# Fused token-major Q/K/V projection, with replicated Q and K transposed on the tensor engine, and the reordered attention pipeline around it

A Trainium2 kernel in raw Bass, reviewed for correctness before it was run.

## The reference

~~~python
import numpy as np
import jax
import jax.numpy as jnp
def _softmax(x, axis=-1):
    return jax.nn.softmax(x, axis=axis)
def _gelu(x):
    return jax.nn.gelu(x, approximate=True)
def _silu(x):
    return jax.nn.silu(x)
def _sigmoid(x):
    return jax.nn.sigmoid(x)
def _layernorm(x, axis=-1, eps=1e-05):
    m = jnp.mean(x, axis=axis, keepdims=True)
    v = jnp.var(x, axis=axis, keepdims=True)
    return (x - m) / jnp.sqrt(v + eps)
def _scatter_add(tgt, idx, src, axis=0):
    return tgt.at[idx].add(src)
def _segment_sum(src, seg, n):
    return jax.ops.segment_sum(src, seg, n)
kernel_name = 'mk_seq_postln_d1_jaxref_r8_2f11e6'
def setup_inputs(seed: int=0):
    np.random.seed(seed)
    _w = jnp.asarray
    def _L0_attn_setup():
        import jax, jax.numpy as jnp
        import numpy as np
        EMBED = 128
        WIN = 128
        NUM_HEADS = 16
        HQ = 16
        HKV = 4
        HEAD_DIM = EMBED // NUM_HEADS
        G = HQ // HKV
        key = jax.random.key(seed)
        k = jax.random.split(key, 5)
        B, S = (1, 256)
        x = jax.random.normal(k[0], (B, S, EMBED), dtype=jnp.float32)
        Wq = jax.random.normal(k[1], (HQ * HEAD_DIM, EMBED), dtype=jnp.float32) * 0.02
        Wk = jax.random.normal(k[2], (HKV * HEAD_DIM, EMBED), dtype=jnp.float32) * 0.02
        Wv = jax.random.normal(k[3], (HKV * HEAD_DIM, EMBED), dtype=jnp.float32) * 0.02
        Wo = jax.random.normal(k[4], (EMBED, HQ * HEAD_DIM), dtype=jnp.float32) * 0.02
        return {'x': x, 'Wq': Wq, 'Wk': Wk, 'Wv': Wv, 'Wo': Wo}
    _L0_attn_in = _L0_attn_setup()
    def _L0_ffn_setup():
        import jax, jax.numpy as jnp
        import numpy as np
        TOP_K = 2
        key = jax.random.key(seed)
        ks = jax.random.split(key, 5)
        B, T, D, E, F = (2, 256, 128, 8, 256)
        scale_d = 1.0 / np.sqrt(D)
        scale_f = 1.0 / np.sqrt(F)
        return {'x': jax.random.normal(ks[0], (B, T, D), jnp.float32), 'kernel_router_DE': jax.random.normal(ks[1], (D, E), jnp.float32) * scale_d, 'kernel_gating_EDF': jax.random.normal(ks[2], (E, D, F), jnp.float32) * scale_d, 'kernel_up_EDF': jax.random.normal(ks[3], (E, D, F), jnp.float32) * scale_d, 'kernel_down_EFD': jax.random.normal(ks[4], (E, F, D), jnp.float32) * scale_f}
    _L0_ffn_in = _L0_ffn_setup()
    _d = {'L0_attn_x': _L0_attn_in['x'], 'L0_attn_Wq': _L0_attn_in['Wq'], 'L0_attn_Wk': _L0_attn_in['Wk'], 'L0_attn_Wv': _L0_attn_in['Wv'], 'L0_attn_Wo': _L0_attn_in['Wo'], 'L0_ffn_kernel_router_DE': _L0_ffn_in['kernel_router_DE'], 'L0_ffn_kernel_gating_EDF': _L0_ffn_in['kernel_gating_EDF'], 'L0_ffn_kernel_up_EDF': _L0_ffn_in['kernel_up_EDF'], 'L0_ffn_kernel_down_EFD': _L0_ffn_in['kernel_down_EFD']}
    _x0 = _d['L0_attn_x']
    _d['L0_attn_x'] = jax.random.normal(jax.random.fold_in(jax.random.key(seed), 1), (2, 2048, 128), dtype=_x0.dtype)
    del _x0
    return _d
def reference(L0_attn_x, L0_attn_Wq, L0_attn_Wk, L0_attn_Wv, L0_attn_Wo, L0_ffn_kernel_router_DE, L0_ffn_kernel_gating_EDF, L0_ffn_kernel_up_EDF, L0_ffn_kernel_down_EFD):
    def _L0_attn_ref(x, Wq, Wk, Wv, Wo):
        import jax, jax.numpy as jnp
        import numpy as np
        EMBED = 128
        WIN = 128
        NUM_HEADS = 16
        HQ = 16
        HKV = 4
        HEAD_DIM = EMBED // NUM_HEADS
        G = HQ // HKV
        B, S, _ = x.shape
        W = 2 * WIN + 1
        scale = 1.0 / np.sqrt(HEAD_DIM).astype(np.float32)
        Q = (x @ Wq.T).reshape(B, S, HKV, G, HEAD_DIM)
        K = (x @ Wk.T).reshape(B, S, HKV, HEAD_DIM)
        V = (x @ Wv.T).reshape(B, S, HKV, HEAD_DIM)
        offs = jnp.arange(W) - WIN
        idx = jnp.arange(S)[:, None] + offs[None, :]
        valid = (idx >= 0) & (idx < S)
        idxc = jnp.clip(idx, 0, S - 1)
        K_win = K[:, idxc]
        V_win = V[:, idxc]
        scores = jnp.einsum('bskgd,bswkd->bskgw', Q, K_win) * scale
        scores = jnp.where(valid[None, :, None, None, :], scores, jnp.float32(-jnp.inf))
        attn = jax.nn.softmax(scores, axis=-1)
        out = jnp.einsum('bskgw,bswkd->bskgd', attn, V_win)
        out = out.reshape(B, S, HQ * HEAD_DIM)
        return out @ Wo.T
    def _L0_ffn_ref(x, kernel_router_DE, kernel_gating_EDF, kernel_up_EDF, kernel_down_EFD):
        import jax, jax.numpy as jnp
        import numpy as np
        TOP_K = 2
        E = kernel_router_DE.shape[-1]
        x = x.astype(jnp.float32)
        router_logits_BTE = jnp.einsum('BTD,DE->BTE', x, kernel_router_DE)
        probs_BTE = jax.nn.softmax(router_logits_BTE.astype(jnp.float32), axis=-1)
        weights_BTX, indices_BTX = jax.lax.top_k(probs_BTE, TOP_K)
        norm_weights_BTX = jax.nn.softmax(weights_BTX, axis=-1)
        one_hot_BTXE = jax.nn.one_hot(indices_BTX, num_classes=E, dtype=jnp.float32)
        full_weights_BTE = jnp.sum(one_hot_BTXE * norm_weights_BTX[..., None], axis=2)
        gating_BTEF = jnp.einsum('BTD,EDF->BTEF', x, kernel_gating_EDF)
        fuse_BTEF = jax.nn.silu(gating_BTEF) * jnp.einsum('BTD,EDF->BTEF', x, kernel_up_EDF)
        down_BTED = jnp.einsum('BTEF,EFD->BTED', fuse_BTEF, kernel_down_EFD)
        out_BTD = jnp.einsum('BTED,BTE->BTD', down_BTED, full_weights_BTE)
        return out_BTD.astype(jnp.float32)
    x = L0_attn_x
    x = _layernorm(x + _L0_attn_ref(x, L0_attn_Wq, L0_attn_Wk, L0_attn_Wv, L0_attn_Wo), axis=-1)
    x = _layernorm(x + _L0_ffn_ref(x, L0_ffn_kernel_router_DE, L0_ffn_kernel_gating_EDF, L0_ffn_kernel_up_EDF, L0_ffn_kernel_down_EFD), axis=-1)
    return x
_drawn_inputs = setup_inputs
def setup_inputs(seed=0):
    import zlib
    import numpy as np
    out = dict(_drawn_inputs(seed))
    spreads = {}
    factors = {'L0_attn_Wq': 8.0, 'L0_attn_Wk': 8.0, 'L0_attn_Wv': 2.886}
    for name, (base, spread) in spreads.items():
        noise = np.random.default_rng([zlib.crc32(name.encode()), seed]).standard_normal(out[name].shape)
        drawn = base * np.exp(spread * noise) if base else spread * noise
        out[name] = jnp.asarray(drawn.astype(out[name].dtype))
    for name, factor in factors.items():
        out[name] = (out[name] * factor).astype(out[name].dtype)
    return out
~~~

## The kernel before

This version passed the check below.

Parts that the change does not touch are left out, as marked.

~~~python
from contextlib import ExitStack
import numpy as np
import concourse.bass as bass
from concourse import mybir
F32 = mybir.dt.float32
F32R = mybir.dt.float32r
BF16 = mybir.dt.bfloat16
I32 = mybir.dt.int32
ALU = mybir.AluOpType
ACT = mybir.ActivationFunctionType
AX = mybir.AxisListType
P = 128
D = 128
SEQ = 2048
NB = 2
TOK = NB * SEQ
NT = TOK // P
TPS = SEQ // P
KV, G, HD = 4, 4, 8
C = 32
CH = P // C
VW = KV * HD
QC = P
TC = CH * QC
NU = 9
SUMS = NU - 1
E, F = 8, 256
FH = F // P
SCALE = 1.0 / float(np.sqrt(np.float32(HD)))
BIG = 1e30
EPS = 1e-5
NG = NT // 4
NH = E * FH
LN_OPS = 15
LN2_OPS = 23
RT_OPS = 23
RSQRT_SEED = 0x5F3759DF
C_ID, C_FLAG, C_REV, C_MASK = 0, P, P + NT, P + NT + E
C_ONES = C_MASK + 6 * P
C_ADD = C_ONES + KV
C_END = C_ADD + 2 * VW
O_AT, DEN_AT = P, 3 * P
ONE_Q, A_LEFT, A_RIGHT, ONE_K, B_LEFT, B_RIGHT, BLOCK = 0, 1, 2, 3, 4, 5, 6
A_UNITS = [(0, 0), (0, 1), (1, 0), (2, 0), (3, 0), (1, 1), (2, 1), (3, 1), None]
def attention_moe(nc, x, xT, wq, wk, wv, wo, wr, wg, wu, wd, consts, kx_rows, blocks, out, v_scr):
    with ExitStack() as ctx:
        def sb(name, shape, dt=F32):
            return ctx.enter_context(nc.sbuf_tensor(name, shape, dt))
        def pb(name):
            return ctx.enter_context(nc.psum_tensor(name, [P, 512], F32))
        def sem(name):
            return ctx.enter_context(nc.semaphore(name))
        cst = sb("cst", [P, C_END])
        blk = sb("blk", [P, KV])
        ident = cst[:, C_ID:C_ID + P]
        mask = sb("mask", [C, 6, P], BF16)
        wq_sb = sb("wq_sb", [P, G, P])
        wk_sb = sb("wk_sb", [P, 96])
        wv_sb = sb("wv_sb", [P, KV * HD])
        wo_sb = sb("wo_sb", [P, D])
        wr_sb = sb("wr_sb", [P, E])
        xt = sb("xt", [P, 4, P])
        z = sb("z", [P, NT, D])
        x1h = sb("x1h", [P, TOK], F32R)
        x1l = sb("x1l", [P, TOK], F32R)
        q = sb("q", [P, 4, TC], F32R)
        kt = sb("kt", [96, P], F32R)
        kx = sb("kx", [P, 4, CH, KV, C], F32R)
        vn = sb("vn", [P, 2, KV * HD])
        vx = sb("vx", [P, 4, CH, VW])
        vx_e = vx[:].rearrange("p s c (v e) -> p s c v e", v=KV)
        probs = sb("probs", [P, 2, NU, TC])
        mp = sb("mp", [P, 3, CH, KV])
        nm = sb("nm", [P, CH, C])
        psums = sb("psums", [P, 2, 2, TC])
        oT = sb("oT", [P, 2 * QC])
        rden = sb("rden", [P // 2, G, 2, KV])
        att = sb("att", [P // 2, 2, G, KV, HD])
        attT = sb("attT", [P, P])
        st6 = sb("st6", [P, 4, 6])
# ... lines 81 to 83 left out
        x1T = sb("x1T", [P, TC])
        rt = sb("rt", [P, 8, 4, E])
        rs = sb("rs", [P, 12, 4])
        wt = sb("wt", [P, NT, E])
# ... lines 88 to 95 left out
        def rt_v(i):
            return rt[:, i]
        pA = [pb("pA0"), pb("pA1")]
        pB = [pb("pB0"), pb("pB1")]
        pW = pb("pW")
        pQ = pb("pQ")
        pM = pb("pM")
        pO = pb("pO")
        s_proj = sem("s_proj")
        s_cst = sem("s_cst")
        s_wts = sem("s_wts")
        s_z = sem("s_z")
        s_kxr = sem("s_kxr")
        s_zero = sem("s_zero")
        s_const = sem("s_const")
        s_raw = [sem(f"s_raw{i}") for i in range(4)]
        s_wd = sem("s_wd")
        s_hi = sem("s_hi")
        s_lo = sem("s_lo")
        xt_in = sem("xt_in")
        kv_psum = sem("kv_psum")
        q_psum = sem("q_psum")
        k_hi = sem("k_hi")
        k_lo = sem("k_lo")
        v_copied = sem("v_copied")
        q_hi = sem("q_hi")
        q_lo = sem("q_lo")
        k_spread = sem("k_spread")
        v_out = sem("v_out")
        v_in = sem("v_in")
        a_psum = sem("a_psum")
# ... lines 127 to 129 left out
        m_in_q = sem("m_in_q")
        b_psum = sem("b_psum")
        exp_done = sem("exp_done")
        pv_done = sem("pv_done")
# ... lines 134 to 164 left out
        def wait(eng, s, n):
            if not isinstance(n, int) or n > 0:
                eng.wait_ge(s, n)
        def upto(n):
            return min(n, NT) if isinstance(n, int) else n
        FIRST, LOOP0, LOOPS = -2, 6, 5
        TAIL = {0: NT, 1: NT + 1, 2: NT + 2, 6: NT + 3, 8: NT + 4, 10: NT + 5}
# ... lines 172 to 179 left out
            with eng.Fori(1, 1 + LOOPS) as it:
                for c in range(2, 6):
                    step(it * 4 + c, c % 4, it - 1 if c == 2 else None, it - 1 if c == 3 else None,
                         it - 1 if c == 4 else None, it - 1 if c == 5 else None)
            for s in range(LOOP0 + 4 * LOOPS, NT):
                one(step, s)
        block = ctx.enter_context(nc.Block())
        @block.sync
        def _(sp):
            for dst, src in ((wk_sb[:], wk), (xt[:].rearrange("p s t -> p (s t)"), xT[:, 0:4 * P]), (wv_sb[:], wv),
                             (wq_sb[:], wq)):
                sp.dma_start(dst, src).then_inc(s_proj, 16)
            sp.dma_start(cst[:], consts).then_inc(s_cst, 16)
            sp.dma_start(probs[96:P, 1, 0:4, :], kx_rows).then_inc(s_kxr, 16)
            sp.dma_start(blk[:], blocks).then_inc(s_cst, 16)
            sp.dma_start(wo_sb[:], wo).then_inc(s_wts, 16)
            sp.dma_start(wr_sb[:], wr).then_inc(s_wts, 16)
            sp.dma_start(z[:], x.rearrange("(t p) d -> p t d", p=P)).then_inc(s_z, 16)
            sp.dma_start(raw[:, 0, :], wg[:, 0:1024]).then_inc(s_raw[0], 16)
            sp.dma_start(raw[:, 1, :], wg[:, 1024:2048]).then_inc(s_raw[1], 16)
            sp.dma_start(wd_sb[:], wd).then_inc(s_wd, 16)
            sp.wait_ge(s_zero, 2)
            x_tiles = xT.rearrange("d (n t) -> d n t", t=P)
            def value(n):
                return n if isinstance(n, int) else sp.snap(sp.to_reg(n))
            def step(s, j, ln, tr, rt, ru):
                x4, v, k = s + 5, s + 1, s + 2
                x_used, x_before, at_x = value(s + 2), value(16 * (x4 - 4)), value(x4)
                v_landed, vx_used, vx_before, v_ready = value(16 * v + 16), value(v - 2), value(64 * v), value(k + 1)
                at_v, at_k = value(v), value(k)
                if has(x4) and (not isinstance(x4, int) or x4 >= 4):
                    wait(sp, q_psum, x_used)
                    wait(sp, xt_in, x_before)
                    sp.dma_start(xt[:, (j + 1) % 4, :], x_tiles[:, bass.ds(at_x, 1), :].rearrange(
                        "d o t -> d (o t)")).then_inc(xt_in, 16)
                if has(v):
                    wait(sp, v_out, v_landed)
                    wait(sp, pv_done, vx_used)
                    wait(sp, v_in, vx_before)
                    for h in range(KV):
                        sp.dma_start(
                            vx_e[h * C:(h + 1) * C, (j + 1) % 4, :, h, 0:HD],
                            v_scr[bass.ds(at_v, 1)].rearrange("o (c k) e -> k (o c) e", k=C)[:, :, h * HD:(h + 1) * HD],
                        ).then_inc(v_in, 16)
                if has(k):
                    wait(sp, v_copied, v_ready)
                    sp.dma_start(v_scr[bass.ds(at_k, 1)].rearrange("o t e -> t (o e)"),
                                 vn[:, j % 2, :]).then_inc(v_out, 16)
                if isinstance(s, int) and s in (0, 1):
                    sp.wait_ge(s_lo, s + 1)
                    sp.dma_start(raw[:, s, :], wu[:, s * 1024:(s + 1) * 1024]).then_inc(s_raw[2 + s], 16)
            steps(sp, step)
            with sp.Fori(0, NG) as b:
                sp.wait_ge(ln2_ops, b * LN2_OPS + LN2_OPS)
                sp.dma_start(out.rearrange("(t p) d -> p t d", p=P)[:, bass.ds(b * 4, 4), :],
                             z[:, bass.ds(b * 4, 4), :]).then_inc(s_out, 16)
            sp.wait_ge(s_out, 16 * NG)
        @block.gpsimd
        def _(pool):
            pool.memset(kx[:].bitcast(F32), 0.0).then_inc(s_zero, 1)
            pool.memset(vx[:], 0.0).then_inc(s_zero, 1)
            pool.memset(nm[:], 0.0).then_inc(s_zero, 1)
            def step(s, j, ln, tr, rt, ru):
                if has(s):
                    sums = psums[:, j % 2]
                    for n in range(SUMS):
                        last = n == SUMS - 1
                        if n == 0:
                            wait(pool, den_psum, s - 1)
                        if n >= 2:
                            wait(pool, sum_ops, SUMS * s + n - (0 if last else 1))
                        if not last:
                            u = 2 * n + 1 if n < 2 else n + 2
                            wait(pool, exp_done, NU * s + u + 1)
                        if last:
                            a, b = sums[:, 0], sums[:, 1]
                        elif n < 2:
                            a, b = probs[:, j % 2, u - 1], probs[:, j % 2, u]
                        else:
                            a, b = sums[:, n % 2], probs[:, j % 2, u]
                        pool.tensor_tensor(sums[:, 0 if last else n % 2], a, b, ALU.add).then_inc(sum_ops, 1)
                if isinstance(s, int) and 0 <= s < 4:
                    hi, lo = ((gh, gl), (uh, ul))[s // 2]
                    cols = slice((s % 2) * 1024, (s % 2 + 1) * 1024)
                    pool.wait_ge(s_hi, s + 1)
                    pool.tensor_tensor(lo[:, cols], raw[:, s % 2, :], hi[:, cols].bitcast(F32),
                                       ALU.subtract).then_inc(s_lo, 1)
                if tr is not None:
                    wait(pool, ln_ops, tr * LN_OPS + LN_OPS)
                    pool.tensor_copy(z[:, bass.ds(tr * 4, 4), :], x1s[:]).then_inc(x1_kept, 1)
            steps(pool, step)
            for s in TAIL.values():
                one(step, s)
        @block.tensor
        def _(pe):
            kx_cols = kx[:].rearrange("p s c v k -> p (s c v k)")
            def scores_a(a, j, u):
                pa = pA[(j + 1 + u) % 2]
                qs = (j + 1) % 4
                if u == 0:
                    wait(pe, q_lo, a + 1)
                    wait(pe, k_spread, a + 1)
                if u == 5:
                    wait(pe, k_spread, upto(a + 2))
                wait(pe, a_max, NU * a + u - 1)
                def keys(qc, i, i1, at, start):
                    while i < i1:
# ... lines 287 to 305 left out
                else:
                    qc, half = A_UNITS[u]
                    mm = keys(qc, qc + 4 * half, qc + 4 * half + 4, 0, True)
                    if half == 0:
                        mm = pe.matmul(pa[:, 0:QC], mask[:, ONE_Q, :], mask[:, A_LEFT, :],
                                       start=False, stop=True, skip_group_check=True)
                mm.then_inc(a_psum, 1)
            def scores_b(s, j, u):
                bank = pB[(j + u) % 2]
                if u == 0:
                    wait(pe, m_in_q, s + 1)
                wait(pe, exp_done, NU * s + u - 1)
                def keys(i, qa, qb):
                    return pe.matmul(bank[:, qa * QC:qb * QC],
# ... lines 320 to 328 left out
                if u == NU - 1:
                    mm = pe.matmul(bank[:, 0:QC], mask[:, ONE_K, :], mask[:, B_RIGHT, :],
                                   start=False, stop=True, skip_group_check=True)
                mm.then_inc(b_psum, 1)
            PV = [[(0, 0, 1, 0)] + [(u, 0, 2, u) for u in (1, 3, 5, 7)],
                  [(0, 1, 2, NU)] + [(u, 0, 2, u) for u in (2, 4, 6, 8)],
                  [(2, 2, 3, 2), (0, 2, 4, NU)] + [(u, 2, 4, u) for u in (3, 5, 7)],
                  [(2, 3, 4, 2 + NU), (1, 2, 4, 1 + NU)] + [(u, 2, 4, u) for u in (4, 6, 8)]]
            ROUNDS = len(PV[0])
            def values(p, j, n):
                if n == 0:
                    wait(pe, exp_done, NU * p + NU)
                    v_tiles = upto(p + 2)
                    wait(pe, v_in, v_tiles * 64)
                    wait(pe, oT_done, p)
                for i, share in enumerate(PV):
                    u, qa, qb, c = share[n]
                    q0 = 2 * (i // 2)
                    mm = pe.matmul(pO[i * VW:(i + 1) * VW, (qa - q0) * QC:(qb - q0) * QC],
                                   vx[:, (j - 2 + c // CH) % 4, c % CH, :],
                                   probs[:, (j - 1) % 2, u, qa * QC:qb * QC],
                                   start=(n == 0), stop=(n == ROUNDS - 1), skip_group_check=True)
                if n == ROUNDS - 1:
                    mm.then_inc(pv_done, 1)
            VALUES_AT, SUMS_AT = (0, 2, 3, 7, 8), 4
            def step(s, j, ln, tr, rt, ru):
                k = s + 2
                if isinstance(s, int) and s == FIRST + 1:
                    pe.wait_ge(s_const, 2)
                if isinstance(s, int) and s == 2:
                    pe.wait_ge(s_wts, 16 * 2)
                if isinstance(s, int) and s == FIRST:
                    pe.wait_ge(s_proj, 16 * 4)
                if has(k):
                    xk = xt[:, (j + 2) % 4, :]
                    if not isinstance(k, int) or k >= 4:
                        wait(pe, xt_in, 16 * (k - 3))
                    wait(pe, v_copied, k)
                    wait(pe, z_done, s - 2)
                    wait(pe, attT_done, s - 2)
                    pe.matmul(pW[0:96, 0:P], wk_sb[:], xk, start=True, stop=True, skip_group_check=True)
                    pe.matmul(pW[:, P:P + KV * HD], xk, wv_sb[:], start=True, stop=True,
                              skip_group_check=True).then_inc(kv_psum, 1)
                    wait(pe, q_lo, k)
                    if rt is not None:
                        wait(pe, x1T_done, rt + 1)
                for g in range(G):
                    if has(k):
                        mm = pe.matmul(pQ[:, g * P:(g + 1) * P], wq_sb[:, g, :], xk, start=True, stop=True,
                                       skip_group_check=True)
                    if has(s) and g == 1:
                        wait(pe, nm_done, s + 1)
                        wait(pe, m_in_q, s)
                        wait(pe, den_done, s - 1)
                        if rt is not None:
                            wait(pe, rt_ops, rt * RT_OPS + 2)
                        pe.transpose(pM[:, 0:QC], nm[:].rearrange("p c v -> p (c v)"), ident).then_inc(m_psum, 1)
                if has(k):
                    mm.then_inc(q_psum, 1)
                w = s - 2
                for u in range(NU):
                    if has(w) and u == 4:
                        wait(pe, att_done, w + 1)
                        wait(pe, v_copied, upto(k + 1))
                    if has(s + 1):
                        scores_a(s + 1, j, u)
                    if has(s - 1) and u in VALUES_AT:
                        values(s - 1, j, VALUES_AT.index(u))
                    if has(s):
                        scores_b(s, j, u)
                    if has(w) and u == 4:
                        for half in range(2):
                            mm = pe.transpose(pW[:, 256 + half * 64:320 + half * 64],
                                              att[:, half].rearrange("p g v d -> p (g v d)"), ident[0:64, 0:64])
                        mm.then_inc(attT_psum, 1)
                    if has(s - 1) and u == SUMS_AT:
                        wait(pe, sum_ops, SUMS * s)
                        wait(pe, att_done, s - 1)
                        for n in range(2 * G):
                            g, half = n // 2, n % 2
                            mm = pe.matmul(pM[0:64, DEN_AT + n * KV:DEN_AT + (n + 1) * KV],
                                           psums[:, (j - 1) % 2, 0, half * 2 * QC + g:(half + 1) * 2 * QC:G],
                                           cst[:, C_ONES:C_ONES + KV], start=True, stop=True, skip_group_check=True)
                        mm.then_inc(den_psum, 1)
                    if has(w) and u == 1:
                        wait(pe, oT_done, w + 1)
                        wait(pe, m_in_q, upto(s + 1))
                        wait(pe, den_done, w + 1)
                        if rt is not None:
                            wait(pe, rt_ops, rt * RT_OPS + 2)
                        for g in range(G):
                            mm = pe.matmul(pM[0:64, O_AT + g * 64:O_AT + (g + 1) * 64], oT[:, g::G],
                                           cst[:, C_ADD:C_ADD + 64], start=True, stop=True, skip_group_check=True)
                        mm.then_inc(o_psum, 1)
                    if has(w) and u == 6:
                        wait(pe, attT_done, w + 1)
                        pe.matmul(pW[:, 384:512], attT[:], wo_sb[:], start=True, stop=True,
                                  skip_group_check=True).then_inc(y_psum, 1)
                    if tr is not None and u == 3:
                        wait(pe, ln_ops, tr * LN_OPS + LN_OPS)
                        wait(pe, q_lo, upto(s + 3))
                        for t in range(4):
                            mm = pe.transpose(pQ[:, t * P:(t + 1) * P], x1s[:, t, :], ident)
                        mm.then_inc(x1T_psum, 1)
                    if tr is not None and u == 7:
                        wait(pe, x1T_done, tr + 1)
                        wait(pe, m_in_q, upto(s + 1))
                        wait(pe, den_done, upto(s))
                        for t in range(4):
                            mm = pe.matmul(pM[:, t * E:(t + 1) * E], x1T[:, t * P:(t + 1) * P], wr_sb[:],
                                           start=True, stop=True, skip_group_check=True)
                        mm.then_inc(lg_psum, 1)
            steps(pe, step)
            pe.wait_ge(s_lo, 4)
            pe.wait_ge(s_wd, 16)
            pe.wait_ge(a_max, NU * NT)
            pe.wait_ge(exp_done, NU * NT)
            def gate_up(b, n):
                cols = slice(n * P, (n + 1) * P)
# ... lines 448 to 456 left out
            def down(b, e):
# ... lines 458 to 462 left out
                for t in range(4):
                    for f in range(FH):
                        n = FH * e + f
                        mm = pe.matmul(bank[:, t * P:(t + 1) * P], hid[:, n % 4, t * P:(t + 1) * P],
                                       wd_sb[:, n, :], start=(f == 0), stop=(f == FH - 1), skip_group_check=True)
                mm.then_inc(d_psum, 1)
            def experts(b, before):
                wait(pe, x1l_done, b + 1)
                for n in range(NH):
                    if before is None and n in TAIL:
                        one(step, TAIL[n])
                    gate_up(b, n)
                    if n % 2 and n >= 3:
                        down(b, (n - 3) // 2)
                    if n == 1 and before is not None:
                        down(before, E - 1)
            experts(0, None)
            with pe.Fori(1, NG) as b:
                experts(b, b - 1)
            down(NG - 1, E - 1)
        @block.scalar
        def _(act):
            act.wait_ge(s_cst, 16 * 2)
            act.copy(mask[:].rearrange("p a b -> p (a b)"), cst[0:C, C_MASK:C_ONES]).then_inc(s_const, 1)
            def step(s, j, ln, tr, rt, ru):
                k, w = s + 2, s - 2
                if has(w):
                    wait(act, pv_done, w + 1)
                    wait(act, o_psum, w)
                    act.copy(oT[:], pO[:, 0:2 * QC]).then_inc(oT_done, 1)
                if has(k):
                    wait(act, kv_psum, k + 1)
                    wait(act, k_spread, k)
                    act.activation(kt[:], pW[0:96, 0:P], ACT.Copy).then_inc(k_hi, 1)
                if has(s):
                    wait(act, m_psum, s + 1)
                    for qc in range(CH):
                        mc = act.activation(q[96:96 + KV, j, qc * QC:(qc + 1) * QC], pM[qc * C:qc * C + KV, 0:QC],
                                            ACT.Copy)
                    mc.then_inc(m_in_q, 1)
                if has(k):
                    wait(act, q_psum, k + 1)
                    wait(act, b_psum, NU * (k - 3))
                    act.activation(q[:, (j + 2) % 4, :].rearrange("p (t g) -> p g t", g=G),
                                   pQ[:].rearrange("p (g t) -> p g t", g=G), ACT.Identity,
                                   bias=cst[:, bass.ds(k + C_FLAG, 1)], scale=SCALE).then_inc(q_hi, 1)
                for u in range(NU):
                    if has(s):
                        wait(act, b_psum, NU * s + u + 1)
                        if u == 0:
                            wait(act, pv_done, s - 1)
                        act.activation(probs[:, j % 2, u, :], pB[(j + u) % 2][:], ACT.Exp).then_inc(exp_done, 1)
                    if has(k) and u == 1:
                        wait(act, k_lo, k + 1)
                        wait(act, b_psum, NU * (k - 2))
                        for v in range(KV):
                            spread = act.activation(kx[0:96, (j + 2) % 4, :, v, :],
                                                    kt[:].bitcast(F32).rearrange("p (c k) -> p c k", c=CH),
                                                    ACT.Copy, scale=blk[0:96, v:v + 1])
                        spread.then_inc(k_spread, 1)
                    if has(w) and u == 4:
                        wait(act, attT_psum, w + 1)
                        wait(act, y_psum, w)
                        act.copy(attT[:], pW[:, 256:384]).then_inc(attT_done, 1)
                    if isinstance(s, int) and 0 <= s < 4 and u == 4:
                        hi = (gh, uh)[s // 2]
                        act.wait_ge(s_raw[s], 16)
                        act.copy(hi[:, (s % 2) * 1024:(s % 2 + 1) * 1024], raw[:, s % 2, :]).then_inc(s_hi, 1)
                    if tr is not None and u == 3:
                        wait(act, x1T_psum, tr + 1)
                        wait(act, lg_psum, tr)
                        wait(act, x1l_done, tr)
                        act.copy(x1T[:], pQ[:]).then_inc(x1T_done, 1)
                        wait(act, x1T_done, tr + 1)
                        act.copy(x1h[:, bass.ds(tr * TC, TC)], x1T[:]).then_inc(x1h_done, 1)
                    if rt is not None and u == 0:
                        wait(act, rt_ops, rt * RT_OPS + 2)
                        act.activation(rt_v(1), rt_v(0), ACT.Exp).then_inc(rt_exp, 1)
                    if ru is not None and u == 4:
# ... lines 542 to 555 left out
        def _(dve):
            def rsqrt_op(n, var, sem_inc):
# ... lines 558 to 569 left out
                op.then_inc(sem_inc, 1)
            def normalise(dst, t, i, sem_inc):
                dve.tensor_scalar(dst, tile(t), mv[:, i, 0:1], nw[:, 1, i:i + 1], ALU.subtract,
                                  ALU.mult).then_inc(sem_inc, 1)
# ... lines 574 to 588 left out
            def rt_op(g, n):
# ... lines 590 to 599 left out
                wait(dve, rt_ops, g * RT_OPS + n)
                def largest(dst, src):
                    return dve.tensor_reduce(dst, src, AX.X, ALU.max)
                if n == 0:
# ... lines 604 to 634 left out
                elif n == 16:
                    op = dve.tensor_tensor(dm, m2, m1, ALU.subtract)
                elif n == 17:
                    op = dve.tensor_scalar(den, e2, 1.0, None, ALU.add)
# ... lines 639 to 643 left out
                    op = dve.tensor_tensor(one1, one1, each(w1), ALU.mult)
                elif n == 21:
                    op = dve.tensor_tensor(one2, one2, each(w2), ALU.mult)
                else:
                    op = dve.tensor_tensor(wt[:, bass.ds(g * 4, 4), :], one1, one2, ALU.add)
                op.then_inc(rt_ops, 1)
            LN_AT = ((0, 1), (2, 3), (4, 5), (6, 7), (8,), (9,), (10,), (11,), (12,))
            RT_AT = ((2,), (3,), (4,), (5,), (6,), (7, 8), (9,), (10, 11), (12,))
            RU_AT = ((13,), (14,), (15,), (16,), (), (17,), (18, 19), (20, 21), (22,))
            dve.wait_ge(s_zero, 3)
            dve.wait_ge(s_kxr, 16)
            dve.tensor_copy(kx[96:P].rearrange("p s c v k -> p (s c v k)"),
                            probs[96:P, 1, 0:4, :].rearrange("p a b -> p (a b)")).then_inc(s_const, 1)
            def step(s, j, ln, tr, rt, ru):
                k, a, w = s + 2, s + 1, s - 2
                if isinstance(s, int) and s == 2:
                    dve.wait_ge(s_z, 16)
                if has(k):
                    wait(dve, k_hi, k + 1)
                    dve.tensor_tensor(kt[64:96, :], pW[64:96, 0:P], kt[64:96, :].bitcast(F32),
                                      ALU.subtract).then_inc(k_lo, 1)
                    wait(dve, v_out, 16 * (k - 1))
                    dve.tensor_copy(vn[:, j % 2, :], pW[:, P:P + KV * HD]).then_inc(v_copied, 1)
                for u in range(NU):
                    if has(s - 3) and u == 0:
                        wait(dve, st_done, s - 2)
                    if has(a):
                        pa = pA[(j + 1 + u) % 2]
                        wait(dve, a_psum, NU * a + u + 1)
                        if u == 0:
                            wait(dve, nm_done, a)
                        if A_UNITS[u] is None:
                            dve.tensor_reduce(mp[:, 2], pa[:].rearrange("p (c v k) -> p c v k", c=CH, v=KV),
                                              AX.X, ALU.max).then_inc(a_max, 1)
# ... lines 678 to 681 left out
                    if has(s - 3) and u == 0:
                        dve.bn_aggr(mv[:, (j - 3) % 4, :], st6[:, (j - 3) % 4, :]).then_inc(mv_done, 1)
                    if ln is not None:
                        for n in LN_AT[u]:
                            ln_op(ln, n)
                    if tr is not None and u < 2:
                        ln_op(tr, LN_OPS - 2 + u)
                    if rt is not None:
                        for n in RT_AT[u]:
                            rt_op(rt, n)
                    if ru is not None:
                        for n in RU_AT[u]:
                            rt_op(ru, n)
                    if tr is not None and u == 5:
                        wait(dve, x1h_done, tr + 1)
                        dve.tensor_tensor(x1l[:, bass.ds(tr * TC, TC)], x1T[:],
                                          x1h[:, bass.ds(tr * TC, TC)].bitcast(F32), ALU.subtract).then_inc(x1l_done, 1)
                    if tr is not None and u == 8:
                        rt_op(tr, 0)
                        rt_op(tr, 1)
                    if has(k) and u == 1:
                        wait(dve, q_hi, k + 1)
                        ql = q[32:64, (j + 2) % 4, :].rearrange("p (t g) -> p g t", g=G)
                        dve.scalar_tensor_tensor(ql, pQ[32:64, :].rearrange("p (g t) -> p g t", g=G), SCALE,
                                                 ql.bitcast(F32), ALU.mult, ALU.subtract).then_inc(q_lo, 1)
                    if has(w) and u == 2:
                        wait(dve, o_psum, w + 1)
                        wait(dve, den_done, w + 1)
                        wait(dve, attT_psum, w)
                        dve.tensor_tensor(
                            att[:].rearrange("p h g v d -> p g h v d"),
                            pM[0:P // 2, O_AT:DEN_AT].rearrange("p (g h v d) -> p g h v d", g=G, h=2, v=KV),
                            rden[:].rearrange("p g h (v o) -> p g h v o", o=1).broadcast_to([P // 2, G, 2, KV, HD]),
                            ALU.mult).then_inc(att_done, 1)
                    if has(s - 1) and u == 5:
                        wait(dve, den_psum, s)
                        wait(dve, att_done, s - 1)
                        dve.reciprocal(rden[:].rearrange("p g h v -> p (g h v)"),
                                       pM[0:P // 2, DEN_AT:DEN_AT + 2 * G * KV]).then_inc(den_done, 1)
                    if has(w) and u == 7:
                        wait(dve, y_psum, w + 1)
                        dve.tensor_tensor(tile(w), pW[:, 384:512], tile(w), ALU.add).then_inc(z_done, 1)
                if has(w):
                    wait(dve, z_done, w + 1)
                if has(a):
                    wait(dve, a_max, NU * a + NU)
                    wait(dve, m_psum, a)
                    dve.tensor_reduce(nm[:, :, 0:KV], mp[:].rearrange("p n c v -> p c v n"), AX.X, ALU.max,
                                      negate=True).then_inc(nm_done, 1)
                if has(w):
                    dve.bn_stats(st6[:, (j - 2) % 4, :], tile(w)).then_inc(st_done, 1)
# ... lines 733 to 789 left out
def constants():
# ... lines 791 to 806 left out
    m[:, A_LEFT] = np.where(v_tok < row, -BIG, 0.0)
    m[:, A_RIGHT] = np.where(v_tok > row, -BIG, 0.0)
    m[:, ONE_K] = row == v_tok
    m[:, B_LEFT] = np.where(row < tok_g, -BIG, 0.0)
    m[:, B_RIGHT] = np.where(row > tok_g, -BIG, 0.0)
    kx_rows = np.zeros((C, 4, CH, KV, C), np.float32)
    for v in range(KV):
        kx_rows[v, :, :, v, :] = 1.0
    for slot in range(4):
        kx_rows[4 + slot, slot] = 1.0
    blocks = np.zeros((P, KV), np.float32)
    for r in range(96):
        blocks[r, (r % 32) // HD] = 1.0
    return cst, kx_rows.reshape(C, 4, TC), blocks
def kernel(L0_attn_x, L0_attn_Wq, L0_attn_Wk, L0_attn_Wv, L0_attn_Wo, L0_ffn_kernel_router_DE,
           L0_ffn_kernel_gating_EDF, L0_ffn_kernel_up_EDF, L0_ffn_kernel_down_EFD):
    from concourse import bacc
    from concourse.bass_utils import run_bass_kernel_spmd
    x = np.ascontiguousarray(L0_attn_x).reshape(TOK, D)
    w_q = np.asarray(L0_attn_Wq).reshape(KV, G, HD, D).transpose(3, 1, 0, 2).reshape(D, G, 1, KV * HD)
    wq = np.zeros((D, G, P), np.float32)
    wq[:, :, 0:96] = np.broadcast_to(w_q, (D, G, 3, KV * HD)).reshape(D, G, 96)
    w_k = np.asarray(L0_attn_Wk).T.reshape(D, 1, KV * HD)
    cst, kx_rows, blocks = constants()
    arrays = {
        "x": x,
        "xT": np.ascontiguousarray(x.T),
        "wq": wq,
        "wk": np.ascontiguousarray(np.broadcast_to(w_k, (D, 3, KV * HD)).reshape(D, 96)),
        "wv": np.ascontiguousarray(np.asarray(L0_attn_Wv).T),
        "wo": np.ascontiguousarray(np.asarray(L0_attn_Wo).reshape(D, KV, G, HD).transpose(2, 1, 3, 0).reshape(P, D)),
        "wr": np.ascontiguousarray(L0_ffn_kernel_router_DE),
        "wg": np.ascontiguousarray(np.asarray(L0_ffn_kernel_gating_EDF).transpose(1, 0, 2).reshape(D, E * F)),
        "wu": np.ascontiguousarray(np.asarray(L0_ffn_kernel_up_EDF).transpose(1, 0, 2).reshape(D, E * F)),
        "wd": np.ascontiguousarray(
            np.asarray(L0_ffn_kernel_down_EFD).reshape(E * FH, P, D).transpose(1, 0, 2)),
        "consts": cst,
        "kx_rows": kx_rows,
        "blocks": blocks,
    }
    nc = bacc.Bacc("TRN2", target_bir_lowering=False, num_devices=1)
    ins = [nc.dram_tensor(n, a.shape, mybir.dt.from_np(a.dtype), kind="ExternalInput").ap() for n, a in arrays.items()]
    out = nc.dram_tensor("out", (TOK, D), F32, kind="ExternalOutput").ap()
    v_scr = nc.dram_tensor("v_scr", (NT, P, KV * HD), F32, kind="Internal").ap()
    attention_moe(nc, *ins, out, v_scr)
    r = run_bass_kernel_spmd(nc, [arrays], core_ids=[0])
    return r.results[0]["out"].reshape(NB, SEQ, D)
~~~

## The change

Each token tile previously needed six fp32 projection matmuls: one for K with tripled weights, one for V, and four for Q with tripled, zero-padded weights. The new version does one matmul with the token tile stationary and a 192-column `w_qkv` moving, so Q, K and V land token-major in `pW`. ScalarE replicates the Q and K columns three times into `qk3`, whose fourth block stays zero, and five PE transposes rebuild the `pQ` and K layouts that the hi/lo split expects. The mask-row transpose, the K and Q evacuations and the semaphores are moved to match, and the host-side weight packing becomes simpler.

~~~diff
--- before.py
+++ after.py
@@ -29,8 +29,10 @@
 SCALE = 1.0 / float(np.sqrt(np.float32(HD)))
 BIG = 1e30
 EPS = 1e-5
 NG = NT // 4
+QKV = (G + 2) * VW
+KT_AT = QKV
 NH = E * FH
 LN_OPS = 15
 LN2_OPS = 23
 RT_OPS = 23
@@ -41,9 +43,9 @@
 C_END = C_ADD + 2 * VW
 O_AT, DEN_AT = P, 3 * P
 ONE_Q, A_LEFT, A_RIGHT, ONE_K, B_LEFT, B_RIGHT, BLOCK = 0, 1, 2, 3, 4, 5, 6
 A_UNITS = [(0, 0), (0, 1), (1, 0), (2, 0), (3, 0), (1, 1), (2, 1), (3, 1), None]
-def attention_moe(nc, x, xT, wq, wk, wv, wo, wr, wg, wu, wd, consts, kx_rows, blocks, out, v_scr):
+def attention_moe(nc, x, xT, w_qkv, wo, wr, wg, wu, wd, consts, kx_rows, blocks, out, v_scr):
     with ExitStack() as ctx:
         def sb(name, shape, dt=F32):
             return ctx.enter_context(nc.sbuf_tensor(name, shape, dt))
         def pb(name):
@@ -53,18 +55,17 @@
         cst = sb("cst", [P, C_END])
         blk = sb("blk", [P, KV])
         ident = cst[:, C_ID:C_ID + P]
         mask = sb("mask", [C, 6, P], BF16)
-        wq_sb = sb("wq_sb", [P, G, P])
-        wk_sb = sb("wk_sb", [P, 96])
-        wv_sb = sb("wv_sb", [P, KV * HD])
+        qkv_sb = sb("qkv_sb", [P, QKV])
         wo_sb = sb("wo_sb", [P, D])
         wr_sb = sb("wr_sb", [P, E])
         xt = sb("xt", [P, 4, P])
         z = sb("z", [P, NT, D])
         x1h = sb("x1h", [P, TOK], F32R)
         x1l = sb("x1l", [P, TOK], F32R)
         q = sb("q", [P, 4, TC], F32R)
+        qk3 = sb("qk3", [P, G + 1, 4, VW])
         kt = sb("kt", [96, P], F32R)
         kx = sb("kx", [P, 4, CH, KV, C], F32R)
         vn = sb("vn", [P, 2, KV * HD])
         vx = sb("vx", [P, 4, CH, VW])
@@ -112,10 +113,11 @@
         s_wd = sem("s_wd")
         s_hi = sem("s_hi")
         s_lo = sem("s_lo")
         xt_in = sem("xt_in")
-        kv_psum = sem("kv_psum")
-        q_psum = sem("q_psum")
+        qkv_psum = sem("qkv_psum")
+        qk3_done = sem("qk3_done")
+        qkT_psum = sem("qkT_psum")
         k_hi = sem("k_hi")
         k_lo = sem("k_lo")
         v_copied = sem("v_copied")
         q_hi = sem("q_hi")
@@ -185,10 +187,9 @@
                 one(step, s)
         block = ctx.enter_context(nc.Block())
         @block.sync
         def _(sp):
-            for dst, src in ((wk_sb[:], wk), (xt[:].rearrange("p s t -> p (s t)"), xT[:, 0:4 * P]), (wv_sb[:], wv),
-                             (wq_sb[:], wq)):
+            for dst, src in ((qkv_sb[:], w_qkv), (xt[:].rearrange("p s t -> p (s t)"), xT[:, 0:4 * P])):
                 sp.dma_start(dst, src).then_inc(s_proj, 16)
             sp.dma_start(cst[:], consts).then_inc(s_cst, 16)
             sp.dma_start(probs[96:P, 1, 0:4, :], kx_rows).then_inc(s_kxr, 16)
             sp.dma_start(blk[:], blocks).then_inc(s_cst, 16)
@@ -207,9 +208,9 @@
                 x_used, x_before, at_x = value(s + 2), value(16 * (x4 - 4)), value(x4)
                 v_landed, vx_used, vx_before, v_ready = value(16 * v + 16), value(v - 2), value(64 * v), value(k + 1)
                 at_v, at_k = value(v), value(k)
                 if has(x4) and (not isinstance(x4, int) or x4 >= 4):
-                    wait(sp, q_psum, x_used)
+                    wait(sp, qkv_psum, x_used)
                     wait(sp, xt_in, x_before)
                     sp.dma_start(xt[:, (j + 1) % 4, :], x_tiles[:, bass.ds(at_x, 1), :].rearrange(
                         "d o t -> d (o t)")).then_inc(xt_in, 16)
                 if has(v):
@@ -238,8 +239,9 @@
         def _(pool):
             pool.memset(kx[:].bitcast(F32), 0.0).then_inc(s_zero, 1)
             pool.memset(vx[:], 0.0).then_inc(s_zero, 1)
             pool.memset(nm[:], 0.0).then_inc(s_zero, 1)
+            pool.memset(qk3[:], 0.0).then_inc(s_zero, 1)
             def step(s, j, ln, tr, rt, ru):
                 if has(s):
                     sums = psums[:, j % 2]
                     for n in range(SUMS):
@@ -357,44 +359,45 @@
                     pe.wait_ge(s_const, 2)
                 if isinstance(s, int) and s == 2:
                     pe.wait_ge(s_wts, 16 * 2)
                 if isinstance(s, int) and s == FIRST:
-                    pe.wait_ge(s_proj, 16 * 4)
+                    pe.wait_ge(s_proj, 16 * 2)
                 if has(k):
                     xk = xt[:, (j + 2) % 4, :]
                     if not isinstance(k, int) or k >= 4:
                         wait(pe, xt_in, 16 * (k - 3))
-                    wait(pe, v_copied, k)
+                    wait(pe, k_lo, k)
                     wait(pe, z_done, s - 2)
-                    wait(pe, attT_done, s - 2)
-                    pe.matmul(pW[0:96, 0:P], wk_sb[:], xk, start=True, stop=True, skip_group_check=True)
-                    pe.matmul(pW[:, P:P + KV * HD], xk, wv_sb[:], start=True, stop=True,
-                              skip_group_check=True).then_inc(kv_psum, 1)
-                    wait(pe, q_lo, k)
-                    if rt is not None:
-                        wait(pe, x1T_done, rt + 1)
-                for g in range(G):
-                    if has(k):
-                        mm = pe.matmul(pQ[:, g * P:(g + 1) * P], wq_sb[:, g, :], xk, start=True, stop=True,
-                                       skip_group_check=True)
-                    if has(s) and g == 1:
+                    pe.matmul(pW[:, 0:QKV], xk, qkv_sb[:], start=True, stop=True,
+                              skip_group_check=True).then_inc(qkv_psum, 1)
+                w = s - 2
+                for u in range(NU):
+                    if has(w) and u == 4:
+                        wait(pe, att_done, w + 1)
+                        wait(pe, k_lo, upto(k + 1))
+                    if has(s + 1):
+                        scores_a(s + 1, j, u)
+                    if has(s) and u == 0:
                         wait(pe, nm_done, s + 1)
                         wait(pe, m_in_q, s)
                         wait(pe, den_done, s - 1)
                         if rt is not None:
                             wait(pe, rt_ops, rt * RT_OPS + 2)
                         pe.transpose(pM[:, 0:QC], nm[:].rearrange("p c v -> p (c v)"), ident).then_inc(m_psum, 1)
-                if has(k):
-                    mm.then_inc(q_psum, 1)
-                w = s - 2
-                for u in range(NU):
-                    if has(w) and u == 4:
-                        wait(pe, att_done, w + 1)
-                        wait(pe, v_copied, upto(k + 1))
-                    if has(s + 1):
-                        scores_a(s + 1, j, u)
                     if has(s - 1) and u in VALUES_AT:
                         values(s - 1, j, VALUES_AT.index(u))
+                    if has(k) and u == 0:
+                        if isinstance(k, int) and k == 0:
+                            pe.wait_ge(s_cst, 16 * 2)
+                        wait(pe, qk3_done, k + 1)
+                        wait(pe, v_copied, k + 1)
+                        wait(pe, q_lo, k)
+                        if rt is not None:
+                            wait(pe, x1T_done, rt + 1)
+                        pe.transpose(pW[:, KT_AT:KT_AT + P], qk3[:, G].rearrange("p n e -> p (n e)"), ident)
+                        for g in range(G):
+                            mm = pe.transpose(pQ[:, g * P:(g + 1) * P], qk3[:, g].rearrange("p n e -> p (n e)"), ident)
+                        mm.then_inc(qkT_psum, 1)
                     if has(s):
                         scores_b(s, j, u)
                     if has(w) and u == 4:
                         for half in range(2):
@@ -482,32 +485,37 @@
             down(NG - 1, E - 1)
         @block.scalar
         def _(act):
             act.wait_ge(s_cst, 16 * 2)
+            act.wait_ge(s_zero, 4)
             act.copy(mask[:].rearrange("p a b -> p (a b)"), cst[0:C, C_MASK:C_ONES]).then_inc(s_const, 1)
             def step(s, j, ln, tr, rt, ru):
                 k, w = s + 2, s - 2
                 if has(w):
                     wait(act, pv_done, w + 1)
                     wait(act, o_psum, w)
                     act.copy(oT[:], pO[:, 0:2 * QC]).then_inc(oT_done, 1)
                 if has(k):
-                    wait(act, kv_psum, k + 1)
-                    wait(act, k_spread, k)
-                    act.activation(kt[:], pW[0:96, 0:P], ACT.Copy).then_inc(k_hi, 1)
+                    wait(act, qkv_psum, k + 1)
+                    wait(act, qkT_psum, k)
+                    act.copy(qk3[:, :, 0:3, :], pW[:, 0:(G + 1) * VW].rearrange(
+                        "p (g o e) -> p g o e", g=G + 1, o=1).broadcast_to([P, G + 1, 3, VW])).then_inc(qk3_done, 1)
                 if has(s):
                     wait(act, m_psum, s + 1)
                     for qc in range(CH):
                         mc = act.activation(q[96:96 + KV, j, qc * QC:(qc + 1) * QC], pM[qc * C:qc * C + KV, 0:QC],
                                             ACT.Copy)
                     mc.then_inc(m_in_q, 1)
                 if has(k):
-                    wait(act, q_psum, k + 1)
-                    wait(act, b_psum, NU * (k - 3))
-                    act.activation(q[:, (j + 2) % 4, :].rearrange("p (t g) -> p g t", g=G),
-                                   pQ[:].rearrange("p (g t) -> p g t", g=G), ACT.Identity,
-                                   bias=cst[:, bass.ds(k + C_FLAG, 1)], scale=SCALE).then_inc(q_hi, 1)
+                    wait(act, qkT_psum, k + 1)
+                    wait(act, k_spread, k)
+                    act.activation(kt[:], pW[0:96, KT_AT:KT_AT + P], ACT.Copy).then_inc(k_hi, 1)
                 for u in range(NU):
+                    if has(k) and u == 1:
+                        wait(act, b_psum, NU * (k - 3))
+                        act.activation(q[:, (j + 2) % 4, :].rearrange("p (t g) -> p g t", g=G),
+                                       pQ[:].rearrange("p (g t) -> p g t", g=G), ACT.Identity,
+                                       bias=cst[:, bass.ds(k + C_FLAG, 1)], scale=SCALE).then_inc(q_hi, 1)
                     if has(s):
                         wait(act, b_psum, NU * s + u + 1)
                         if u == 0:
                             wait(act, pv_done, s - 1)
@@ -649,22 +657,20 @@
                 op.then_inc(rt_ops, 1)
             LN_AT = ((0, 1), (2, 3), (4, 5), (6, 7), (8,), (9,), (10,), (11,), (12,))
             RT_AT = ((2,), (3,), (4,), (5,), (6,), (7, 8), (9,), (10, 11), (12,))
             RU_AT = ((13,), (14,), (15,), (16,), (), (17,), (18, 19), (20, 21), (22,))
-            dve.wait_ge(s_zero, 3)
+            dve.wait_ge(s_zero, 4)
             dve.wait_ge(s_kxr, 16)
             dve.tensor_copy(kx[96:P].rearrange("p s c v k -> p (s c v k)"),
                             probs[96:P, 1, 0:4, :].rearrange("p a b -> p (a b)")).then_inc(s_const, 1)
             def step(s, j, ln, tr, rt, ru):
                 k, a, w = s + 2, s + 1, s - 2
                 if isinstance(s, int) and s == 2:
                     dve.wait_ge(s_z, 16)
                 if has(k):
-                    wait(dve, k_hi, k + 1)
-                    dve.tensor_tensor(kt[64:96, :], pW[64:96, 0:P], kt[64:96, :].bitcast(F32),
-                                      ALU.subtract).then_inc(k_lo, 1)
+                    wait(dve, qk3_done, k + 1)
                     wait(dve, v_out, 16 * (k - 1))
-                    dve.tensor_copy(vn[:, j % 2, :], pW[:, P:P + KV * HD]).then_inc(v_copied, 1)
+                    dve.tensor_copy(vn[:, j % 2, :], pW[:, (G + 1) * VW:QKV]).then_inc(v_copied, 1)
                 for u in range(NU):
                     if has(s - 3) and u == 0:
                         wait(dve, st_done, s - 2)
                     if has(a):
@@ -698,8 +704,12 @@
                                           x1h[:, bass.ds(tr * TC, TC)].bitcast(F32), ALU.subtract).then_inc(x1l_done, 1)
                     if tr is not None and u == 8:
                         rt_op(tr, 0)
                         rt_op(tr, 1)
+                    if has(k) and u == 0:
+                        wait(dve, k_hi, k + 1)
+                        dve.tensor_tensor(kt[64:96, :], pW[64:96, KT_AT:KT_AT + P], kt[64:96, :].bitcast(F32),
+                                          ALU.subtract).then_inc(k_lo, 1)
                     if has(k) and u == 1:
                         wait(dve, q_hi, k + 1)
                         ql = q[32:64, (j + 2) % 4, :].rearrange("p (t g) -> p g t", g=G)
                         dve.scalar_tensor_tensor(ql, pQ[32:64, :].rearrange("p (g t) -> p g t", g=G), SCALE,
@@ -822,19 +832,14 @@
            L0_ffn_kernel_gating_EDF, L0_ffn_kernel_up_EDF, L0_ffn_kernel_down_EFD):
     from concourse import bacc
     from concourse.bass_utils import run_bass_kernel_spmd
     x = np.ascontiguousarray(L0_attn_x).reshape(TOK, D)
-    w_q = np.asarray(L0_attn_Wq).reshape(KV, G, HD, D).transpose(3, 1, 0, 2).reshape(D, G, 1, KV * HD)
-    wq = np.zeros((D, G, P), np.float32)
-    wq[:, :, 0:96] = np.broadcast_to(w_q, (D, G, 3, KV * HD)).reshape(D, G, 96)
-    w_k = np.asarray(L0_attn_Wk).T.reshape(D, 1, KV * HD)
+    w_q = np.asarray(L0_attn_Wq).reshape(KV, G, HD, D).transpose(3, 1, 0, 2).reshape(D, P)
     cst, kx_rows, blocks = constants()
     arrays = {
         "x": x,
         "xT": np.ascontiguousarray(x.T),
-        "wq": wq,
-        "wk": np.ascontiguousarray(np.broadcast_to(w_k, (D, 3, KV * HD)).reshape(D, 96)),
-        "wv": np.ascontiguousarray(np.asarray(L0_attn_Wv).T),
+        "w_qkv": np.ascontiguousarray(np.concatenate([w_q, np.asarray(L0_attn_Wk).T, np.asarray(L0_attn_Wv).T], axis=1)),
         "wo": np.ascontiguousarray(np.asarray(L0_attn_Wo).reshape(D, KV, G, HD).transpose(2, 1, 3, 0).reshape(P, D)),
         "wr": np.ascontiguousarray(L0_ffn_kernel_router_DE),
         "wg": np.ascontiguousarray(np.asarray(L0_ffn_kernel_gating_EDF).transpose(1, 0, 2).reshape(D, E * F)),
         "wu": np.ascontiguousarray(np.asarray(L0_ffn_kernel_up_EDF).transpose(1, 0, 2).reshape(D, E * F)),
~~~

## The check

The check is the build for the chip, then a run in the instruction-level simulator with its race detector on. The run must end, and the outputs must be finite and agree with the reference within bounds. The ways it can end:

A. it passes
B. a data race: two accesses to the same memory (SBUF, PSUM or DRAM) that nothing orders, a PSUM bank conflict among them
C. a semaphore race: a wait that different increments can meet, or an increment or clear that is not ordered with a wait and can change what the wait sees
D. deadlock or hang: instructions wait on each other for ever, whether the build finds the cycle, the simulator stops, or the run times out
E. NaN or inf turns up in an output or on the way
F. wrong values: finite, but they differ from the reference by more than the check allows
G. a read of memory that was never written or still holds another tile's data, or an access out of bounds
H. the build refuses the kernel: no space, an operand or instruction that the hardware rules do not allow, or a check of the builder such as low-precision accumulation
I. the chip stops the program with an error

## The review, before the run

The place that deserves the least trust is bank `pW`. The K transpose now occupies columns 192:320, because `KT_AT = QKV = 192`. The attention transposes occupy 256:384, so 64 columns are shared, and the whole bank must also be kept free of simultaneous access.

**`pW`, step s, k = s+2, w = s-2.**
- The QKV matmul writes 0:192 after `wait(pe, k_lo, k)` and `wait(pe, z_done, s - 2)`. The first covers the previous K reads, since VectorE's `k_lo` itself waited for ScalarE's `k_hi`. The second covers the previous y read.
- The dropped `attT_done, s - 2` wait is redundant. In step s-1 the PE already waited `attT_done, w + 1` at u == 6, which is the same count.
- ScalarE reads 0:160 after `qkv_psum`. VectorE reads 160:192 only after `qk3_done`, so the two reads do not meet.
- The K transpose waits `qk3_done, k + 1` and `v_copied, k + 1`, so both reads are over. The older attT data in 256:320 was consumed before the u == 6 wait of step s-1.
- The attT transposes at u == 4 wait `k_lo, upto(k + 1)`, so the K columns have been read by both engines. In the tail `upto` gives 32, which is the total of `k_lo`.

**`pQ`.** The transposes wait `q_lo, k` and, after a router step, `x1T_done, rt + 1`. ScalarE's `q_hi` precedes VectorE's `q_lo`. The x1 transposes at u == 3 wait `q_lo, upto(s + 3)`. This is closed.

**`qk3`, a single buffer.** It is rewritten only after `wait(act, qkT_psum, k)`. That increment sits on the last of the five in-order transposes. The zero block comes from the fourth Pool memset. ScalarE waits `s_zero, 4` first, and the PE inherits that order through `qk3_done`.

**`kt`.** The write waits `k_spread, k`, so the previous spread has been read. The chain `k_hi`, `k_lo`, `k_spread` is kept.

**`xt` reuse.** Slot (s+5)%4 last held tile s+1. SP waits `qkv_psum` at s+2, and no other instruction reads `xt`.

**Deadlock.** In step s the PE issues QKV, scores_a unit 0, the mask-row transpose, the first values round, then the five transposes.
- ScalarE's `qk3` copy needs QKV and the previous `qkT_psum`. VectorE's V copy needs only that copy and an old `v_out`.
- ScalarE waits `m_psum, s + 1` before `qkT_psum, k + 1`, and the PE produces them in that order.
- `k_lo` on VectorE comes after the unit-0 reduction, whose scores the PE issues before the transposes.
- A router step at u == 0 may wait for ScalarE's exp, which follows scores_b unit 0. That needs `v_copied`, already given at VectorE's step top, and not `k_lo`.

**First step, s = -2.** The PE waits `s_proj` at 32 from two DMAs and `s_cst` at 32 before it uses `ident`. Before its first step ScalarE waits only for DMAs and memsets. Zero and negative waits are skipped by `wait`.

**Mask-row transpose.** It moved after scores_a unit 0 but keeps all its waits. `nm_done, s + 1` comes from VectorE step s-1, so nothing is circular.

**`q` slot.** `q_hi` moved to u == 1 and keeps `b_psum, NU * (k - 3)`. That covers tile k-4, the previous user of the slot.

**Layout.** The `w_q` column is g·32 + v·8 + d. Each 128-column block of `qk3` transposes to three copies plus 32 zero rows, for Q exactly the old weight layout. K is block 4, V is columns 160:192, and the argument order matches `arrays`.

**Operands and space.** The broadcast source and the `qk3[:, :, 0:3, :]` output are both [128, 5, 3, 32]. The SBUF change is +3328 − 2560 = 768 bytes per partition. Every output stays within one 2 KiB bank. There is one more semaphore than before.

**Numerics.** The fp32 products use the same contraction. fp32 PE transposes were already used for the layernorm output that feeds the router. In the attention steps `pW` and `pQ` hold no accumulation groups, so clearing written-bits there harms nothing.

What remains is the code not shown: a reference to a removed semaphore, or an SBUF budget already almost full.

Chances: A 0.89, B 0.04, C 0.01, D 0.02, E 0.005, F 0.015, G 0.005, H 0.013, I 0.002.

Forecast: A.

## The result

The version passed the check.

## An earlier try

An earlier version of this change failed with a data race:

~~~text
PsumBankConflict: PSUM bank conflict (core 0): Activation READ(pW) and the earlier DVE READ(pW) both use PSUM bank 4, partitions 0-31, and nothing orders them: the earlier instruction is DVE instruction #2 and engine Activation is only synchronized with DVE instructions through #0. Two engines may not access one 2048-byte PSUM bank within the same 32-partition quadrant at the same time, reads included and whether or not their bytes overlap (here partitions 0-127 on DVE and 0-127 on Activation): the bank is one single-ported RAM per partition and the hardware does not arbitrate. On trn2 the NEFF runs to completion and NRT reports TRAINIUM_NC_ERROR_TYPE_PSUM_COLLISION (NRT_EXEC_COMPLETED_WITH_ERR, code 1004), a colliding read can return corrupted data and a colliding Activation or DVE write is mostly dropped; measured for every pairing of a PE write, an Activation read or write and a DVE read or write in one block, clean across quadrants and across banks. Order the two with a semaphore wait, or put them on different banks. (neuron-cc's scheduler fences such pairs, in a pass concourse does not run; Tile serializes the accesses to each PSUM bank.)
[cut]
~~~

From that version to this one:

~~~diff
--- before.py
+++ after.py
@@ -480,18 +480,19 @@
                     if n == 1 and before is not None:
                         down(before, E - 1)
             experts(0, None)
             with pe.Fori(1, NG) as b:
                 experts(b, b - 1)
             down(NG - 1, E - 1)
         @block.scalar
         def _(act):
             act.wait_ge(s_cst, 16 * 2)
+            act.wait_ge(s_zero, 4)
             act.copy(mask[:].rearrange("p a b -> p (a b)"), cst[0:C, C_MASK:C_ONES]).then_inc(s_const, 1)
             def step(s, j, ln, tr, rt, ru):
                 k, w = s + 2, s - 2
                 if has(w):
                     wait(act, pv_done, w + 1)
                     wait(act, o_psum, w)
                     act.copy(oT[:], pO[:, 0:2 * QC]).then_inc(oT_done, 1)
                 if has(k):
                     wait(act, qkv_psum, k + 1)
@@ -660,19 +661,19 @@
             dve.wait_ge(s_zero, 4)
             dve.wait_ge(s_kxr, 16)
             dve.tensor_copy(kx[96:P].rearrange("p s c v k -> p (s c v k)"),
                             probs[96:P, 1, 0:4, :].rearrange("p a b -> p (a b)")).then_inc(s_const, 1)
             def step(s, j, ln, tr, rt, ru):
                 k, a, w = s + 2, s + 1, s - 2
                 if isinstance(s, int) and s == 2:
                     dve.wait_ge(s_z, 16)
                 if has(k):
-                    wait(dve, qkv_psum, k + 1)
+                    wait(dve, qk3_done, k + 1)
                     wait(dve, v_out, 16 * (k - 1))
                     dve.tensor_copy(vn[:, j % 2, :], pW[:, (G + 1) * VW:QKV]).then_inc(v_copied, 1)
                 for u in range(NU):
                     if has(s - 3) and u == 0:
                         wait(dve, st_done, s - 2)
                     if has(a):
                         pa = pA[(j + 1 + u) % 2]
                         wait(dve, a_psum, NU * a + u + 1)
                         if u == 0:
~~~

## Why

The version passed the check: the build, the simulator run with the race detector, and the comparison of values. The earlier try decides the riskiest place, which is PSUM bank `pW`.

**Two reads of one QKV result.** After the QKV matmul, ScalarE copies columns 0:160 into `qk3` and VectorE copies columns 160:192 into `vn`. The columns are disjoint but share a bank. The earlier try let both engines start on `wait(dve, qkv_psum, k + 1)` and its ScalarE twin. The detector reported `Activation READ(pW) and the earlier DVE READ(pW)`, "reads included and whether or not their bytes overlap".

The report gives partitions 0-127 on both engines. That fits the `qk3` copy and the `vn` copy; the two `kt` operations read only 0:96 and 64:96. The passing version has `wait(dve, qk3_done, k + 1)`, so VectorE's read starts after ScalarE's has completed.

**The next write and read of the bank.** The K transpose into 192:320 waits on both `qk3_done, k + 1` and `v_copied, k + 1`. ScalarE's next read of `pW`, into `kt`, waits `qkT_psum, k + 1`, so it also comes after the V copy. Without the `v_copied` wait, the transpose could write while VectorE reads. That slip was not run.

**K reads against the next QKV matmul.** The V copy now stands before the `kt` subtraction on VectorE; before the change it stood after it. The old `wait(pe, v_copied, k)` would therefore no longer cover the K reads, and the new line is `wait(pe, k_lo, k)`.

At s = -1, k is 1. Of ScalarE's and VectorE's work on tile 0, the PE has waited in the step before only for `qk3_done` and `v_copied` to reach 1, and `s_const` says nothing of the K reads. With the old wait, the matmul could meet the `kt` reads in the same bank. This was not run.

**Attention transposes.** They write 256:384, which shares 64 columns with the K transpose. They wait `k_lo, upto(k + 1)`. They also wait `att_done, w + 1`, which VectorE raises at u == 2, after the subtraction at u == 0. This place is covered twice.

**`qk3`.** ScalarE rewrites it after `wait(act, qkT_psum, k)`, which sits on the last of five in-order transposes. The Pool memset of `qk3` and ScalarE's first copy write overlapping bytes. `act.wait_ge(s_zero, 4)` orders them.

The earlier try lacked that line. There, ScalarE's waits up to that copy led back only to DMAs and the PE, so the two writes were unordered. A late memset would have replaced the copied values with zeros. The part of the message that is printed names the bank conflict, and no report shown names this second fault.

**Order of issue.** ScalarE waits `m_psum, s + 1` before `qkT_psum, k + 1`, and the PE issues the mask-row transpose before the five. `v_copied` stands at the top of VectorE's step, ahead of its unit-0 work, so the five transposes do not depend on that work. The run ended.

**Layout.** Columns g·32 + v·8 + d, three copies and 32 zero rows reproduce the old weight order. The passing values agree with this.

The evidence does not settle which waits the detector would have missed if removed one by one, nor the margin in the error bounds.

## On a chip

No chip run is shown. The PSUM skill page says access by two engines to one bank and quadrant at the same time raises an error and can corrupt data; the semaphores in the code order the `pW` accesses traced above whatever the timing. Nothing shown tells how closely the chip's fp32 matmul and transpose values match the simulator's.

## The review in hindsight

The review was right. The step that decided it is "VectorE reads 160:192 only after `qk3_done`, so the two reads do not meet", backed by its opening remark that the whole bank must be kept free of simultaneous access. The earlier try failed on exactly that pair.

The review also closed the other line that differs from the earlier try: "ScalarE waits `s_zero, 4` first". It followed the bank onward to the K transpose with "so both reads are over", and checked that `v_copied` is raised before any router step can hold VectorE. No real flaw was found in these steps.

## What to carry to other kernels

When one matmul replaces several and two engines evacuate different columns of its bank, the two reads need an order between them; a shared wait on the matmul gives none. When two operations on one engine swap places, check each wait that relied on the later one to cover the earlier. When a buffer gains a memset, order the first writer on another engine after it, as well as the readers.
